# A hand-synchronised five-engine graph-attention layer with residual and layer norm: setup projections, chunked adjacency products and the pipelined epilogue

A Trainium2 kernel in raw Bass, reviewed for correctness before it was run.

## The reference

~~~python
import numpy as np
import jax
import jax.numpy as jnp
def _softmax(x, axis=-1):
    return jax.nn.softmax(x, axis=axis)
def _gelu(x):
    return jax.nn.gelu(x, approximate=True)
def _silu(x):
    return jax.nn.silu(x)
def _sigmoid(x):
    return jax.nn.sigmoid(x)
def _layernorm(x, axis=-1, eps=1e-05):
    m = jnp.mean(x, axis=axis, keepdims=True)
    v = jnp.var(x, axis=axis, keepdims=True)
    return (x - m) / jnp.sqrt(v + eps)
def _scatter_add(tgt, idx, src, axis=0):
    return tgt.at[idx].add(src)
def _segment_sum(src, seg, n):
    return jax.ops.segment_sum(src, seg, n)
kernel_name = 'mk_adj_resnorm_d1_adj_r2_9131c3'
def setup_inputs(seed: int=0):
    np.random.seed(seed)
    _w = jnp.asarray
    def _rec_inputs():
        import jax
        import jax.numpy as jnp
        _gk = jax.random.key(seed)
        x = -0.0005963 + 1.001 * jax.random.normal(jax.random.fold_in(_gk, 1), (2048, 256), jnp.float32)
        _a = jax.random.bernoulli(jax.random.fold_in(_gk, 2), 0.00390625, (2048, 2048))
        _af = _a.astype(jnp.float32)
        adj = _af
        return (x, adj)
    x, adj = _rec_inputs()
    def _L0_gnn_setup():
        import jax, jax.numpy as jnp
        import numpy as np
        N = 3072
        D_IN = 256
        D_OUT = 256
        DENSITY = 0.005
        key = jax.random.key(seed)
        ks = jax.random.split(key, 12)
        x = jax.random.normal(ks[0], (N, D_IN), dtype=jnp.float32)
        adj_a = (jax.random.uniform(ks[1], (N, N)) < DENSITY).astype(jnp.float32)
        adj_b = (jax.random.uniform(ks[2], (N, N)) < DENSITY).astype(jnp.float32)
        W_sa = jax.random.normal(ks[3], (D_IN, D_OUT), dtype=jnp.float32) * (1.414 / np.sqrt(D_IN + D_OUT))
        a_sa = jax.random.normal(ks[4], (1, 2 * D_OUT), dtype=jnp.float32) * (1.414 / np.sqrt(1 + 2 * D_OUT))
        stdv = 1.0 / np.sqrt(D_OUT)
        W_gcnb = jax.random.uniform(ks[5], (D_IN, D_OUT), minval=-stdv, maxval=stdv, dtype=jnp.float32)
        b_gcnb = jax.random.uniform(ks[6], (D_OUT,), minval=-stdv, maxval=stdv, dtype=jnp.float32)
        s = 1.0 / np.sqrt(2 * D_IN)
        Wa = jax.random.uniform(ks[7], (1, 2 * D_IN), minval=-s, maxval=s, dtype=jnp.float32)
        ba = jax.random.uniform(ks[8], (1,), minval=-s, maxval=s, dtype=jnp.float32)
        Wb = jax.random.uniform(ks[9], (1, 2 * D_IN), minval=-s, maxval=s, dtype=jnp.float32)
        bb = jax.random.uniform(ks[10], (1,), minval=-s, maxval=s, dtype=jnp.float32)
        return {'x': x, 'adj_a': adj_a, 'adj_b': adj_b, 'W_sa': W_sa, 'a_sa': a_sa, 'W_gcnb': W_gcnb, 'b_gcnb': b_gcnb, 'Wa': Wa, 'ba': ba, 'Wb': Wb, 'bb': bb}
    _L0_gnn_all = _L0_gnn_setup()
    _L0_gnn_in = {k: v for k, v in _L0_gnn_all.items() if k in ('W_sa', 'a_sa', 'W_gcnb', 'b_gcnb', 'Wa', 'ba', 'Wb', 'bb')}
    del _L0_gnn_all
    return {'x': x, 'adj': adj, 'L0_gnn_W_sa': _L0_gnn_in['W_sa'], 'L0_gnn_a_sa': _L0_gnn_in['a_sa'], 'L0_gnn_W_gcnb': _L0_gnn_in['W_gcnb'], 'L0_gnn_b_gcnb': _L0_gnn_in['b_gcnb'], 'L0_gnn_Wa': _L0_gnn_in['Wa'], 'L0_gnn_ba': _L0_gnn_in['ba'], 'L0_gnn_Wb': _L0_gnn_in['Wb'], 'L0_gnn_bb': _L0_gnn_in['bb']}
def reference(x, adj, L0_gnn_W_sa, L0_gnn_a_sa, L0_gnn_W_gcnb, L0_gnn_b_gcnb, L0_gnn_Wa, L0_gnn_ba, L0_gnn_Wb, L0_gnn_bb):
    import jax
    import jax.numpy as jnp
    def _L0_gnn_ref(x, adj_a, adj_b, W_sa, a_sa, W_gcnb, b_gcnb, Wa, ba, Wb, bb):
        import jax, jax.numpy as jnp
        import numpy as np
        N = 3072
        D_IN = 256
        D_OUT = 256
        DENSITY = 0.005
        type_sum_a = adj_a @ x
        type_sum_b = adj_b @ x
        attn_a = jax.nn.sigmoid(jnp.concatenate([type_sum_a, x], axis=1) @ Wa.T + ba)
        attn_b = jax.nn.sigmoid(jnp.concatenate([type_sum_b, x], axis=1) @ Wb.T + bb)
        h = x @ W_sa
        Hd = h.shape[1]
        s_left = h @ a_sa[0, :Hd]
        s_right = h @ a_sa[0, Hd:]
        scores = s_left[:, None] + s_right[None, :]
        e = jnp.where(adj_a != 0, jnp.exp(-jax.nn.leaky_relu(scores, 0.01)), 0.0)
        attn = e / (jnp.sum(e, axis=1, keepdims=True) + 1e-05)
        x_a = attn @ h
        x_b = adj_b @ (x @ W_gcnb) + b_gcnb
        return jax.nn.sigmoid(attn_a * x_a + attn_b * x_b)
    x = _layernorm(x + _L0_gnn_ref(x, adj, adj, L0_gnn_W_sa, L0_gnn_a_sa, L0_gnn_W_gcnb, L0_gnn_b_gcnb, L0_gnn_Wa, L0_gnn_ba, L0_gnn_Wb, L0_gnn_bb), axis=-1)
    return x
_drawn_inputs = setup_inputs
def setup_inputs(seed=0):
    import zlib
    import numpy as np
    out = dict(_drawn_inputs(seed))
    spreads = {}
    factors = {'L0_gnn_a_sa': 2.762, 'L0_gnn_b_gcnb': 8.0, 'L0_gnn_Wa': 2.769}
    for name, (base, spread) in spreads.items():
        noise = np.random.default_rng([zlib.crc32(name.encode()), seed]).standard_normal(out[name].shape)
        drawn = base * np.exp(spread * noise) if base else spread * noise
        out[name] = jnp.asarray(drawn.astype(out[name].dtype))
    for name, factor in factors.items():
        out[name] = (out[name] * factor).astype(out[name].dtype)
    return out
~~~

## The kernel

A first version; none has passed the check yet.

The kernel computes the two gates, the masked exponential attention and the GCN branch as three accumulated products per 128-row block. The leaky-ReLU exponential is split into two separable branches, selected by comparing `s_left` with `-s_right`. Adjacency rows arrive in 256-row chunks, are transposed on the tensor engine as the bf16 high halves of fp32 words, and are scaled by a power of two per source row. The right operands are kept as an fp16 high part plus an fp16 residual, so the products are close to fp32. Every engine runs its own loop, and explicit semaphores double-buffer chunks, banks and epilogue rows.

~~~python
from contextlib import ExitStack
import concourse.bass as bass
from concourse import mybir
P = 128
F32 = mybir.dt.float32
BF16 = mybir.dt.bfloat16
FP16 = mybir.dt.float16
I32 = mybir.dt.int32
ALU = mybir.AluOpType
ACT = mybir.ActivationFunctionType
AX_X = mybir.AxisListType.X
SLOPE = 0.01
DEN_EPS = 1e-5
LN_EPS = 1e-5
EXP_ROOM = 80.0
ROW_SIZE = 4096.0
EXPONENT = 0x7F800000
CHUNK_BLOCKS = 2
GROUP = 4
def build(nc, x, adj, w_sa, a_sa, w_gcnb, b_gcnb, wa, ba, wb, bb, out):
    n, d = x.shape
    T = n // P
    KH = d // P
    CI = CHUNK_BLOCKS * P
    CHUNKS = n // CI
    GROUPS = T // GROUP
    HC = d + 4
    GC = d + 2
    MC = d + 2
    LOOP_PAIRS = (CHUNKS - 2) // 2
    MATS = 3
    x_v = x.rearrange("(t p) d -> p t d", p=P)
    adj_v = adj.rearrange("(q p) m -> q p m", p=P)
    out_v = out.rearrange("(q p) d -> q p d", p=P)
    with ExitStack() as ctx:
        def sb(name, shape, dt):
            return ctx.enter_context(nc.sbuf_tensor(name, shape, dt))
        def sem(name):
            return ctx.enter_context(nc.semaphore(name))
        x_sb = sb("x_sb", [P, T, d], F32)
        adj_raw = sb("adj_raw", [P, 2, CHUNK_BLOCKS, n], F32)
        left = sb("left", [P, 2, MATS, T, CI], BF16)
        right = sb("right", [P, MATS, T, 2, MC], FP16)
        s_left_row = sb("s_left_row", [P, n], F32)
        hx = sb("hx", [P, T, HC], F32)
        gx = sb("gx", [P, T, GC], F32)
        w_all = sb("w_all", [P, KH, HC + GC], F32)
        b_bc = sb("b_bc", [P, d], F32)
        gate_b = sb("gate_b", [P, 2], F32)
        xT = sb("xT", [P, 2, d], F32)
        ident_f = sb("ident_f", [P, P], F32)
        ident_b = sb("ident_b", [P, P], BF16)
        ones = sb("ones", [P, P], F32)
        diag = sb("diag", [P, GROUP, P], F32)
        row_max = sb("row_max", [P, T, 2], F32)
        row_top = sb("row_top", [P, T], F32)
        row_pow = sb("row_pow", [P, T], F32)
        row_inv = sb("row_inv", [P, T], F32)
        s_clip = sb("s_clip", [P, 2, T], F32)
        s_neg = sb("s_neg", [P, T], F32)
        u_raw = sb("u_raw", [P, 2, T], F32)
        p_raw = sb("p_raw", [P, 2, T], F32)
        p_top = sb("p_top", [P, 2, T], BF16)
        p_gate = sb("p_gate", [P, 2, T], F32)
        p_rec = sb("p_rec", [P, 2, T], F32)
        p_rest = sb("p_rest", [P, 2, T], F32)
        scale = sb("scale", [P, MATS, T], F32)
        uv = sb("uv", [P, T, 2], F32)
        gate_x = sb("gate_x", [P, T, 2], F32)
        z = sb("z", [P, 2, 2], F32)
        attn = sb("attn", [P, 2, 2], F32)
        den_b = sb("den_b", [P, 2, 1], F32)
        den = sb("den", [P, 2, 1], F32)
        rden = sb("rden", [P, 2, 1], F32)
        alpha = sb("alpha", [P, 2, 2], F32)
        xb = sb("xb", [P, 2, d], F32)
        mix = sb("mix", [P, 2, d], F32)
        y = sb("y", [P, 2, d], F32)
        stats = sb("stats", [P, 2, 6], F32)
        mean_var = sb("mean_var", [P, 2, 2], F32)
        var_eps = sb("var_eps", [P, 2, 1], F32)
        minus_half = sb("minus_half", [P, 1], F32)
        rstd = sb("rstd", [P, 2, 1], F32)
        y_out = sb("y_out", [P, 2, d], F32)
        a_bc = y[:, :, :].rearrange("p b d -> p (b d)")
        a_prod = mix[:, 0, :]
        tp_bank = [ctx.enter_context(nc.psum_tensor(f"tp_bank{i}", [P, 512], F32)) for i in range(2)]
        acc = [ctx.enter_context(nc.psum_tensor(f"acc{i}", [P, 512], F32)) for i in range(2 * MATS)]
        h_bank, g_bank, s_bank = acc[0:2], acc[2:4], acc[4:6]
        w_loaded = sem("w_loaded")
        small_loaded = sem("small_loaded")
        x_loaded = [sem(f"x_loaded{g}") for g in range(GROUPS)]
        adj_loaded = [sem(f"adj_loaded{i}") for i in range(2)]
        consts_zeroed = sem("consts_zeroed")
        consts_ready = sem("consts_ready")
        w_vecs_ready = sem("w_vecs_ready")
        xT_in_psum = sem("xT_in_psum")
        xT_ready = sem("xT_ready")
        hg_in_psum = sem("hg_in_psum")
        hg_copied = sem("hg_copied")
        row_max_ready = sem("row_max_ready")
        cols = sem("cols")
        exps_ready = sem("exps_ready")
        scale_ready = sem("scale_ready")
        high_ready = sem("high_ready")
        low_ready = sem("low_ready")
        diag_ready = sem("diag_ready")
        s_row_in_psum = sem("s_row_in_psum")
        s_row_ready = sem("s_row_ready")
        adjT_in_psum = sem("adjT_in_psum")
        a_ready = sem("a_ready")
        gates_ready = sem("gates_ready")
        bc_ready = sem("bc_ready")
        sums_ready = sem("sums_ready")
        sums_read = sem("sums_read")
        z_ready = sem("z_ready")
        attn_ready = sem("attn_ready")
        den_b_ready = sem("den_b_ready")
        den_ready = sem("den_ready")
        rden_ready = sem("rden_ready")
        alpha_ready = sem("alpha_ready")
        xb_gated_ready = sem("xb_gated_ready")
        mix_b_ready = sem("mix_b_ready")
        sig_ready = sem("sig_ready")
        y_ready = sem("y_ready")
        stats_ready = sem("stats_ready")
        mean_var_ready = sem("mean_var_ready")
        var_eps_ready = sem("var_eps_ready")
        rstd_ready = sem("rstd_ready")
        out_ready = sem("out_ready")
        out_stored = [sem(f"out_stored{b}") for b in range(2)]
        def adj_bf16(par, b, t):
            words = adj_raw[:, par, b, :].bitcast(BF16).rearrange("p (m two) -> p m two", two=2)
            return words[:, t * P:(t + 1) * P, 1]
        def is_first(c):
            return isinstance(c, int) and c == 0
        def tp_slot(g, u):
            bank = tp_bank[g % 2][:, :].bitcast(BF16)
            return bank[:, u * CI:(u + 1) * CI]
        block = ctx.enter_context(nc.Block())
        @block.sync
        def _(sp):
            def load_adj(c, par):
                for b in range(CHUNK_BLOCKS):
                    sp.dma_start(adj_raw[:, par, b, :], adj_v[bass.ds(c * CHUNK_BLOCKS + b, 1), :, :]
                                 .rearrange("q p m -> p (q m)")).then_inc(adj_loaded[par], 16)
            def store_chunk(c):
                for b in range(CHUNK_BLOCKS):
                    sp.wait_ge(out_ready, c * CHUNK_BLOCKS + b + 1)
                    sp.dma_start(out_v[bass.ds(c * CHUNK_BLOCKS + b, 1), :, :].rearrange("q p d -> p (q d)"),
                                 y_out[:, b, :]).then_inc(out_stored[b], 16)
            def step(c, par, load):
                if load:
                    sp.wait_ge(adjT_in_psum, (c + 2) * GROUPS)
                    load_adj(c + 3, 1 - par)
                store_chunk(c)
            for g in range(GROUPS):
                sp.dma_start(x_sb[:, g * GROUP:(g + 1) * GROUP, :],
                             x_v[:, g * GROUP:(g + 1) * GROUP, :]).then_inc(x_loaded[g], 16)
            load_adj(0, 0)
            load_adj(1, 1)
            sp.wait_ge(adjT_in_psum, GROUPS)
            load_adj(2, 0)
            with sp.Fori(0, (CHUNKS - 4) // 2) as k:
                for par in range(2):
                    step(2 * k + par, par, True)
            for c in range(CHUNKS - 4, CHUNKS):
                step(c, c % 2, c + 3 < CHUNKS)
            for b in range(CHUNK_BLOCKS):
                sp.wait_ge(out_stored[b], 16 * CHUNKS)
        @block.tensor
        def _(pe):
            pe.wait_ge(consts_ready, 3)
            def transpose_x(t):
                if t % GROUP == 0:
                    pe.wait_ge(x_loaded[t // GROUP], 16)
                if t >= 2:
                    pe.wait_ge(xT_ready, t - 1)
                for k in range(KH):
                    mm = nc.tensor.transpose(tp_bank[t % 2][:, k * P:(k + 1) * P],
                                             x_sb[:, t, k * P:(k + 1) * P], ident_f[:, :])
                mm.then_inc(xT_in_psum, 1)
            def project(t):
                pe.wait_ge(xT_ready, t + 1)
                if t >= 2:
                    pe.wait_ge(hg_copied, t - 1)
                for bank, c0, c1 in ((h_bank, 0, HC), (g_bank, HC, HC + GC)):
                    for k in range(KH):
                        mm = nc.tensor.matmul(bank[t % 2][:, 0:c1 - c0], xT[:, t % 2, k * P:(k + 1) * P],
                                              w_all[:, k, c0:c1], start=(k == 0), stop=(k == KH - 1))
                mm.then_inc(hg_in_psum, 1)
            transpose_x(0)
            pe.wait_ge(w_loaded, 16 * 6)
            pe.wait_ge(w_vecs_ready, 2 * KH)
            for t in range(T):
                if t + 1 < T:
                    transpose_x(t + 1)
                project(t)
            def transpose_group(c, par, rnd, g, first=False):
                if g == 0:
                    pe.wait_ge(adj_loaded[par], 16 * CHUNK_BLOCKS * rnd)
                if first and g < 2:
                    pe.wait_ge(xT_ready, T)
                else:
                    pe.wait_ge(a_ready, c * GROUPS + g - 1)
                for u in range(GROUP):
                    for b in range(CHUNK_BLOCKS):
                        mm = nc.tensor.transpose(tp_slot(g, u)[:, b * P:(b + 1) * P],
                                                 adj_bf16(par, b, g * GROUP + u), ident_b[:, :])
                mm.then_inc(adjT_in_psum, 1)
            for g in range(GROUPS):
                transpose_group(0, 0, 1, g, first=True)
            for g in range(GROUPS):
                pe.wait_ge(diag_ready, GROUP * (g + 1))
                if g >= 2:
                    pe.wait_ge(s_row_ready, g - 1)
                nc.tensor.matmul(s_bank[g % 2][:, :], ones[:, :], diag[:, :, :].rearrange("p a b -> p (a b)"),
                                 start=True, stop=True).then_inc(s_row_in_psum, 1)
            def product(c, par, b, m, first):
                for t in range(T):
                    g = t // GROUP
                    if b == 0 and t % GROUP == 0:
                        if m == 0:
                            pe.wait_ge(a_ready, c * GROUPS + g + 1)
                        else:
                            pe.wait_ge(bc_ready, 2 * (c * GROUPS + g) + m)
                    if first:
                        pe.wait_ge(high_ready, m * T + t + 1)
                        pe.wait_ge(low_ready, m * T + t + 1)
                    for half in range(2):
                        mm = nc.tensor.matmul(acc[b * MATS + m][:, 0:MC],
                                              left[:, par, m, t, b * P:(b + 1) * P],
                                              right[:, m, t, half, :],
                                              start=(t == 0 and half == 0), stop=(t == T - 1 and half == 1))
                return mm
            def step(k, par, nxt, first=False):
                c = 2 * k + par
                for b in range(CHUNK_BLOCKS):
                    q = c * CHUNK_BLOCKS + b
                    for m in range(MATS):
                        if b == 0 and nxt:
                            transpose_group(c + 1, 1 - par, k + par + 1, m)
                            if m == MATS - 1:
                                transpose_group(c + 1, 1 - par, k + par + 1, GROUPS - 1)
                        if m == 0:
                            if first:
                                pe.wait_ge(hg_copied, T)
                                pe.wait_ge(s_row_ready, GROUPS)
                            else:
                                pe.wait_ge(sums_read, q - 1)
                        mm = product(c, par, b, m, first and b == 0)
                    mm.then_inc(sums_ready, 1)
            step(0, 0, True, first=True)
            step(0, 1, True)
            with pe.Fori(1, LOOP_PAIRS) as k:
                for par in range(2):
                    step(k, par, True)
            step(LOOP_PAIRS, 0, True)
            step(LOOP_PAIRS, 1, False)
        @block.scalar
        def _(act):
            act.dma_start(w_all[:, :, 0:d], w_sa.rearrange("(k p) n -> p k n", p=P)).then_inc(w_loaded, 16)
            act.dma_start(w_all[:, :, HC:HC + d], w_gcnb.rearrange("(k p) n -> p k n", p=P)).then_inc(w_loaded, 16)
            act.dma_start(a_bc, a_sa[0, :].partition_broadcast(P)).then_inc(small_loaded, 16)
            for row, c1, c2 in ((wa, HC + d, d + 2), (wb, HC + d + 1, d + 3)):
                for half, col in ((0, c1), (1, c2)):
                    act.dma_start(w_all[:, :, col:col + 1],
                                  row[0:1, half * d:(half + 1) * d].rearrange("a (k p) -> p k a", p=P),
                                  allow_slow_non_contiguous=True).then_inc(w_loaded, 16)
            act.dma_start(b_bc[:, :], b_gcnb.partition_broadcast(P)).then_inc(small_loaded, 16)
            act.dma_start(gate_b[:, 0:1], ba.partition_broadcast(P)).then_inc(small_loaded, 16)
            act.dma_start(gate_b[:, 1:2], bb.partition_broadcast(P)).then_inc(small_loaded, 16)
            def copy_xT(t):
                act.wait_ge(xT_in_psum, t + 1)
                if t >= 2:
                    act.wait_ge(hg_in_psum, t - 1)
                nc.scalar.activation(xT[:, t % 2, :], tp_bank[t % 2][:, 0:d], ACT.Copy).then_inc(xT_ready, 1)
            def copy_hg(t):
                act.wait_ge(hg_in_psum, t + 1)
                nc.scalar.activation(hx[:, t, :], h_bank[t % 2][:, 0:HC], ACT.Copy)
                nc.scalar.activation(gx[:, t, :], g_bank[t % 2][:, 0:GC], ACT.Copy).then_inc(hg_copied, 1)
            copy_xT(0)
            for t in range(T):
                if t + 1 < T:
                    copy_xT(t + 1)
                copy_hg(t)
            act.wait_ge(cols, 1)
            nc.scalar.activation(u_raw[:, 0, :], s_clip[:, 0, :], ACT.Exp, scale=-1.0)
            nc.scalar.activation(u_raw[:, 1, :], hx[:, :, d], ACT.Exp, scale=-SLOPE)
            nc.scalar.activation(p_raw[:, 0, :], hx[:, :, d + 1], ACT.Exp, scale=-SLOPE)
            nc.scalar.activation(p_raw[:, 1, :], s_clip[:, 1, :], ACT.Exp, scale=-1.0).then_inc(exps_ready, 1)
            def copy_a(c, par, g, recycled=True):
                if g == 0 and recycled:
                    act.wait_ge(sums_ready, (c - 1) * CHUNK_BLOCKS)
                act.wait_ge(adjT_in_psum, c * GROUPS + g + 1)
                for u in range(GROUP):
                    t = g * GROUP + u
                    op = nc.scalar.activation(left[:, par, 0, t, :], tp_slot(g, u), ACT.Copy,
                                              scale=row_pow[:, t:t + 1])
                op.then_inc(a_ready, 1)
            def high(m, t):
                src = gx[:, t, :] if m == 0 else hx[:, t, 0:d]
                dst = right[:, m, t, 0, 0:GC if m == 0 else d]
                nc.scalar.activation(dst, src, ACT.Copy, scale=scale[:, m, t:t + 1]).then_inc(high_ready, 1)
            act.wait_ge(scale_ready, 1)
            for t in range(T):
                high(0, t)
                if t % GROUP == GROUP - 1:
                    copy_a(0, 0, t // GROUP, recycled=False)
            for g in range(GROUPS):
                act.wait_ge(s_row_in_psum, g + 1)
                nc.scalar.activation(s_left_row[:, g * 512:(g + 1) * 512], s_bank[g % 2][:, :],
                                     ACT.Copy).then_inc(s_row_ready, 1)
            act.wait_ge(scale_ready, 2)
            for m in (1, 2):
                for t in range(T):
                    high(m, t)
            def epilogue(c, b):
                q = c * CHUNK_BLOCKS + b
                act.wait_ge(z_ready, q + 1)
                nc.scalar.activation(attn[:, b, :], z[:, b, :], ACT.Sigmoid).then_inc(attn_ready, 1)
                act.wait_ge(attn_ready, q + 1)
                nc.scalar.activation(xb[:, b, :], xb[:, b, :], ACT.Copy,
                                     scale=attn[:, b, 1:2]).then_inc(xb_gated_ready, 1)
                act.wait_ge(sums_read, q + 1)
                nc.scalar.activation(mix[:, b, :], mix[:, b, :], ACT.Sigmoid).then_inc(sig_ready, 1)
            def step(c, par, nxt, recycled=True):
                if nxt:
                    for g in range(GROUPS):
                        copy_a(c + 1, 1 - par, g, recycled)
                for b in range(CHUNK_BLOCKS):
                    epilogue(c, b)
            step(0, 0, True, recycled=False)
            step(1, 1, True)
            with act.Fori(1, LOOP_PAIRS) as k:
                for par in range(2):
                    step(2 * k + par, par, True)
            step(CHUNKS - 2, 0, True)
            step(CHUNKS - 1, 1, False)
        @block.vector
        def _(dve):
            dve.wait_ge(small_loaded, 16 * 4)
            dve.wait_ge(w_loaded, 16 * 6)
            done = 0
            for k in range(KH):
                for side in range(2):
                    if done:
                        dve.wait_ge(w_vecs_ready, done)
                    nc.vector.tensor_tensor_reduce(out=a_prod, in0=w_all[:, k, 0:d],
                                                   in1=a_bc[:, side * d:(side + 1) * d], scale=1.0, scalar=0.0,
                                                   op0=ALU.mult, op1=ALU.add,
                                                   accum_out=w_all[:, k, d + side:d + side + 1]
                                                   ).then_inc(w_vecs_ready, 1)
                    done += 1
            for t in range(T):
                dve.wait_ge(hg_copied, t + 1)
                nc.vector.tensor_reduce(row_max[:, t, 0:1], hx[:, t, 0:d], AX_X, ALU.max,
                                        apply_absolute_value=True)
                nc.vector.tensor_reduce(row_max[:, t, 1:2], gx[:, t, :], AX_X, ALU.max,
                                        apply_absolute_value=True).then_inc(row_max_ready, 1)
            nc.vector.tensor_scalar(s_clip[:, :, :], hx[:, :, d:d + 2].rearrange("p t s -> p s t"),
                                    -EXP_ROOM, EXP_ROOM, ALU.max, ALU.min).then_inc(cols, 1)
            dve.wait_ge(row_max_ready, T)
            nc.vector.scalar_tensor_tensor(out=row_top[:, :], in0=row_max[:, :, 0], scalar=1.0,
                                           in1=row_max[:, :, 1], op0=ALU.max, op1=ALU.max).then_inc(cols, 1)
            nc.vector.tensor_scalar(s_neg[:, :], hx[:, :, d + 1], -1.0, None, ALU.mult)
            dve.wait_ge(cols, 2)
            nc.vector.tensor_scalar(row_pow[:, :].bitcast(I32), row_top[:, :].bitcast(I32), EXPONENT, None,
                                    ALU.bitwise_and).then_inc(cols, 1)
            dve.wait_ge(cols, 3)
            nc.vector.tensor_scalar(row_inv[:, :].bitcast(I32), row_pow[:, :].bitcast(I32), EXPONENT, None,
                                    ALU.bitwise_xor).then_inc(cols, 1)
            dve.wait_ge(cols, 4)
            nc.vector.tensor_scalar(scale[:, 0, :], row_inv[:, :], ROW_SIZE / 2, None,
                                    ALU.mult).then_inc(scale_ready, 1)
            dve.wait_ge(exps_ready, 1)
            nc.vector.tensor_copy(p_top[:, :, :], p_raw[:, :, :]).then_inc(cols, 1)
            dve.wait_ge(cols, 5)
            nc.vector.tensor_copy(p_gate[:, :, :], p_top[:, :, :]).then_inc(cols, 1)
            dve.wait_ge(cols, 6)
            nc.vector.reciprocal(p_rec[:, :, :], p_gate[:, :, :]).then_inc(cols, 1)
            dve.wait_ge(cols, 7)
            nc.vector.tensor_tensor(p_rest[:, :, :], p_raw[:, :, :], p_rec[:, :, :], ALU.mult).then_inc(cols, 1)
            dve.wait_ge(cols, 8)
            dve.wait_ge(scale_ready, 1)
            for m in (1, 2):
                op = nc.vector.tensor_tensor(scale[:, m, :], p_rest[:, m - 1, :], scale[:, 0, :], ALU.mult)
            op.then_inc(scale_ready, 1)
            nc.vector.tensor_scalar(uv[:, :, :], u_raw[:, :, :].rearrange("p s t -> p t s"), 1.0 / ROW_SIZE, None,
                                    ALU.mult)
            for s in range(2):
                nc.vector.tensor_scalar(gate_x[:, :, s:s + 1], hx[:, :, d + 2 + s:d + 3 + s], gate_b[:, s:s + 1],
                                        None, ALU.add)
            dve.wait_ge(scale_ready, 2)
            for m in (1, 2):
                op = nc.vector.tensor_copy(right[:, m, :, 0, d], scale[:, m, :])
            op.then_inc(cols, 1)
            nc.vector.memset(right[:, 1:3, :, :, d + 1:d + 2], 0.0)
            dve.wait_ge(cols, 9)
            for m in (1, 2):
                nc.vector.tensor_tensor(right[:, m, :, 1, d], scale[:, m, :], right[:, m, :, 0, d], ALU.subtract)
            for g in range(GROUPS):
                if g >= 1:
                    dve.wait_ge(s_row_in_psum, g)
                for u in range(GROUP):
                    t = g * GROUP + u
                    nc.vector.tensor_scalar(diag[:, u, :], ident_f[:, :], hx[:, t, d:d + 1], None,
                                            ALU.mult).then_inc(diag_ready, 1)
            def low(m, t):
                src = gx[:, t, :] if m == 0 else hx[:, t, 0:d]
                width = GC if m == 0 else d
                dve.wait_ge(high_ready, m * T + t + 1)
                nc.vector.scalar_tensor_tensor(out=right[:, m, t, 1, 0:width], in0=src,
                                               scalar=scale[:, m, t:t + 1], in1=right[:, m, t, 0, 0:width],
                                               op0=ALU.mult, op1=ALU.subtract).then_inc(low_ready, 1)
            def gate_group(c, par, g, recycled=True):
                if g == 0 and recycled:
                    dve.wait_ge(sums_ready, (c - 1) * CHUNK_BLOCKS)
                n_group = c * GROUPS + g
                s_row = s_left_row[:, bass.ds(c * CI, CI)]
                for m, cmp in ((1, ALU.is_lt), (2, ALU.is_ge)):
                    for u in range(GROUP):
                        t = g * GROUP + u
                        op = nc.vector.tensor_scalar(left[:, par, m, t, :], s_row, s_neg[:, t:t + 1],
                                                     p_gate[:, m - 1, t:t + 1], cmp, ALU.mult)
                    op.then_inc(gates_ready, 1)
                dve.wait_ge(a_ready, n_group + 1)
                for m in (1, 2):
                    dve.wait_ge(gates_ready, 2 * n_group + m)
                    grp = left[:, par, m, g * GROUP:(g + 1) * GROUP, :].rearrange("p t i -> p (t i)")
                    a_grp = left[:, par, 0, g * GROUP:(g + 1) * GROUP, :].rearrange("p t i -> p (t i)")
                    nc.vector.tensor_tensor(grp, grp, a_grp, ALU.mult).then_inc(bc_ready, 1)
            def epilogue(c, b):
                q = c * CHUNK_BLOCKS + b
                acc_a, acc_b, acc_c = acc[b * MATS:(b + 1) * MATS]
                dve.wait_ge(sums_ready, q + 1)
                uv_q = uv[:, bass.ds(q, 1), :].rearrange("p q s -> p (q s)")
                gate_q = gate_x[:, bass.ds(q, 1), :].rearrange("p q s -> p (q s)")
                nc.vector.scalar_tensor_tensor(out=z[:, b, :], in0=acc_a[:, d:d + 2], scalar=1.0 / ROW_SIZE,
                                               in1=gate_q, op0=ALU.mult, op1=ALU.add)
                nc.vector.tensor_tensor(den_b[:, b, :], acc_b[:, d:d + 1], uv_q[:, 1:2],
                                        ALU.mult).then_inc(den_b_ready, 1)
                nc.vector.scalar_tensor_tensor(out=xb[:, b, :], in0=acc_a[:, 0:d], scalar=1.0 / ROW_SIZE,
                                               in1=b_bc[:, :], op0=ALU.mult, op1=ALU.add).then_inc(z_ready, 1)
                dve.wait_ge(den_b_ready, q + 1)
                nc.vector.scalar_tensor_tensor(out=den[:, b, :], in0=acc_c[:, d:d + 1], scalar=uv_q[:, 0:1],
                                               in1=den_b[:, b, :], op0=ALU.mult, op1=ALU.add).then_inc(den_ready, 1)
                dve.wait_ge(den_ready, 2 * q + 1)
                nc.vector.tensor_scalar(den[:, b, :], den[:, b, :], DEN_EPS, None, ALU.add).then_inc(den_ready, 1)
                dve.wait_ge(den_ready, 2 * q + 2)
                nc.vector.reciprocal(rden[:, b, :], den[:, b, :]).then_inc(rden_ready, 1)
                dve.wait_ge(rden_ready, q + 1)
                dve.wait_ge(attn_ready, q + 1)
                nc.vector.tensor_scalar(alpha[:, b, :], uv_q, rden[:, b, :], attn[:, b, 0:1], ALU.mult,
                                        ALU.mult).then_inc(alpha_ready, 1)
                dve.wait_ge(alpha_ready, q + 1)
                dve.wait_ge(xb_gated_ready, q + 1)
                nc.vector.scalar_tensor_tensor(out=mix[:, b, :], in0=acc_b[:, 0:d], scalar=alpha[:, b, 1:2],
                                               in1=xb[:, b, :], op0=ALU.mult,
                                               op1=ALU.add).then_inc(mix_b_ready, 1)
                dve.wait_ge(mix_b_ready, q + 1)
                nc.vector.scalar_tensor_tensor(out=mix[:, b, :], in0=acc_c[:, 0:d], scalar=alpha[:, b, 0:1],
                                               in1=mix[:, b, :], op0=ALU.mult, op1=ALU.add).then_inc(sums_read, 1)
                dve.wait_ge(y_ready, q + 1)
                nc.vector.bn_stats(stats[:, b, :], y[:, b, :]).then_inc(stats_ready, 1)
                if b > 0 or not is_first(c):
                    normalise(c, b - 1) if b > 0 else normalise(c - 1, CHUNK_BLOCKS - 1)
                else:
                    dve.wait_ge(stats_ready, q + 1)
                nc.vector.bn_aggr(mean_var[:, b, :], stats[:, b, :]).then_inc(mean_var_ready, 1)
                dve.wait_ge(mean_var_ready, q + 1)
                nc.vector.tensor_scalar(var_eps[:, b, :], mean_var[:, b, 1:2], LN_EPS, None,
                                        ALU.add).then_inc(var_eps_ready, 1)
            def normalise(c, b, more=True):
                q = c * CHUNK_BLOCKS + b
                if more:
                    dve.wait_ge(stats_ready, q + 2)
                dve.wait_ge(rstd_ready, q + 1)
                if not is_first(c):
                    dve.wait_ge(out_stored[b], 16 * c)
                nc.vector.tensor_scalar(y_out[:, b, :], y[:, b, :], mean_var[:, b, 0:1], rstd[:, b, :],
                                        ALU.subtract, ALU.mult).then_inc(out_ready, 1)
            def step(c, par, nxt, recycled=True):
                if nxt:
                    for g in range(GROUPS):
                        gate_group(c + 1, 1 - par, g, recycled)
                for b in range(CHUNK_BLOCKS):
                    epilogue(c, b)
            for t in range(T):
                low(0, t)
            dve.wait_ge(s_row_ready, GROUPS)
            for g in range(GROUPS):
                gate_group(0, 0, g, recycled=False)
            for m in (1, 2):
                for t in range(T):
                    low(m, t)
            step(0, 0, True, recycled=False)
            step(1, 1, True)
            with dve.Fori(1, LOOP_PAIRS) as k:
                for par in range(2):
                    step(2 * k + par, par, True)
            step(CHUNKS - 2, 0, True)
            step(CHUNKS - 1, 1, False)
            normalise(CHUNKS - 1, CHUNK_BLOCKS - 1, more=False)
        @block.gpsimd
        def _(pool):
            nc.gpsimd.memset(ident_f[:, :], 0.0).then_inc(consts_zeroed, 1)
            nc.gpsimd.memset(ident_b[:, :], 0.0).then_inc(consts_zeroed, 1)
            nc.gpsimd.memset(minus_half[:, :], -0.5)
            nc.gpsimd.memset(ones[:, :], 1.0).then_inc(consts_ready, 1)
            pool.wait_ge(consts_zeroed, 2)
            for m in (ident_f, ident_b):
                nc.gpsimd.affine_select(out=m[:, :], in_=m[:, :], compare_op=ALU.not_equal, fill=1.0, base=0,
                                        pattern=[[-1, P]], channel_multiplier=1).then_inc(consts_ready, 1)
            def finish(c, b, recycled):
                q = c * CHUNK_BLOCKS + b
                pool.wait_ge(sig_ready, q + 1)
                if recycled:
                    pool.wait_ge(out_ready, q - 1)
                nc.gpsimd.tensor_tensor(y[:, b, :], x_sb[:, bass.ds(q, 1), :].rearrange("p q d -> p (q d)"),
                                        mix[:, b, :], ALU.add).then_inc(y_ready, 1)
                pool.wait_ge(var_eps_ready, q + 1)
                nc.gpsimd.tensor_tensor(rstd[:, b, :], var_eps[:, b, :], minus_half[:, :],
                                        ALU.pow).then_inc(rstd_ready, 1)
            for b in range(CHUNK_BLOCKS):
                finish(0, b, False)
            with pool.Fori(1, CHUNKS) as c:
                for b in range(CHUNK_BLOCKS):
                    finish(c, b, True)
_INS = ["x", "adj", "L0_gnn_W_sa", "L0_gnn_a_sa", "L0_gnn_W_gcnb", "L0_gnn_b_gcnb",
        "L0_gnn_Wa", "L0_gnn_ba", "L0_gnn_Wb", "L0_gnn_bb"]
def kernel(**inputs):
    import numpy as _np
    import concourse.bacc as _bacc
    from concourse import mybir as _mybir
    from concourse.bass_utils import run_bass_kernel_spmd as _run
    nc = _bacc.Bacc("TRN2", target_bir_lowering=False, num_devices=1)
    arrays, args = {}, []
    for name in _INS:
        a = _np.ascontiguousarray(inputs[name])
        arrays[f"in_{name}_dram"] = a
        args.append(nc.dram_tensor(f"in_{name}_dram", a.shape, _mybir.dt.from_np(a.dtype), kind="ExternalInput").ap())
    o = nc.dram_tensor("out_dram", tuple(inputs["x"].shape), _mybir.dt.float32, kind="ExternalOutput").ap()
    build(nc, *args, o)
    r = _run(nc, [arrays], core_ids=[0])
    return r.results[0]["out_dram"]
~~~

## The check

The check is the build for the chip, then a run in the instruction-level simulator with its race detector on. The run must end, and the outputs must be finite and agree with the reference within bounds. The ways it can end:

A. it passes
B. a data race: two accesses to the same memory (SBUF, PSUM or DRAM) that nothing orders, a PSUM bank conflict among them
C. a semaphore race: a wait that different increments can meet, or an increment or clear that is not ordered with a wait and can change what the wait sees
D. deadlock or hang: instructions wait on each other for ever, whether the build finds the cycle, the simulator stops, or the run times out
E. NaN or inf turns up in an output or on the way
F. wrong values: finite, but they differ from the reference by more than the check allows
G. a read of memory that was never written or still holds another tile's data, or an access out of bounds
H. the build refuses the kernel: no space, an operand or instruction that the hardware rules do not allow, or a check of the builder such as low-precision accumulation
I. the chip stops the program with an error

## The review, before the run

With n=2048 and d=256: T=16, CHUNKS=8, GROUPS=4, LOOP_PAIRS=3.

**Space.** The SBUF tensors sum to about 209.7 KB per partition. The Trainium skill's SBUF page gives about 208 KiB (212,992 bytes) usable, so they fit with about 3 KB spare. PSUM uses 2 + 6 banks, exactly eight.

**Adjacency buffers.** SP loads chunk c+3 after `adjT_in_psum >= (c+2)*GROUPS`, so chunk c+1 of the same parity has been transposed. The PE waits for `16 * CHUNK_BLOCKS * rnd`. The `rnd` value `k+par+1` is right for chunks 1 to 7, the wait ending at 128. No later round is in flight at any such wait. Loads 0 to 7 are all issued, the last at c=4.

**Transpose banks.** Group N reuses bank N%2 after `a_ready >= N-1`. The first two groups wait for `xT_ready >= T` instead.

**Accumulators.** `sums_read >= q-1` means epilogue q-2 has finished with the same three banks. The setup aliases (`h_bank, g_bank, s_bank`) are closed by `hg_copied >= T` and `s_row_ready >= GROUPS`.

**left.** ACT and DVE both wait for `sums_ready >= (c-1)*2`, which is the end of chunk c-2. PE consumption follows `a_ready` and `bc_ready = 2*(4c+g)+m`, matching the increment order.

**right.** Columns 0 to 257 are written in both halves for all three matrices. The column-d and zero-column writes precede `low_ready` in DVE order.

**Same-engine reads.** `cols` counts 1 to 9 and each dependent step waits. `s_neg`, `uv` and `gate_x` carry no increment, but a later counted DVE instruction is waited on before they are read. `den`, `rden`, `alpha`, `mix` and `mean_var` each have a wait. `minus_half` has no increment of its own. The later `ones` memset feeds `consts_ready`, and that chain runs through the PE back to Pool.

**Epilogue reuse.** `y[b]` is rewritten after `out_ready >= q-1`. `y_out[b]` waits for `out_stored[b] >= 16*c`. `mix`, `xb`, `z`, `attn` and `var_eps` are covered by the previous row's waits. The `a_bc` and `a_prod` aliases die in setup.

**Deadlock.** In PE step c, transpose group 2 of chunk c+1 needs `copy_a(c+1,0)`. That needs chunk c-1's sums and ACT's epilogue c-1, both already reachable. DVE gates chunk c+1 before epilogue c; the PE supplies those transposes before finishing block 0, without needing epilogue c. SP's store of chunk c waits for epilogue (c+1,0), whose adjacency was loaded earlier. The final wait of 16*8 matches eight stores per b.

**Numerics.** `row_inv` is 2/row_pow through the exponent xor, so `scale[0]` is 4096/row_pow. Scaled values stay near or below 8192, inside fp16. `left` is exact: a bf16 factor times a power of two. The branch pairing is consistent: `is_lt` with the slope exponentials and uv[1], `is_ge` with uv[0]. Rows without edges give 0 times 1e5, which is finite. The transposed layout and the gate columns agree with the reference.

**Doubtful places.** The least trusted line is `scalar=uv_q[:, 0:1]` in the `den` instruction. Inside the loop q is a register value, so this is a pointer scalar at a dynamic address; every other pointer scalar is static. The PSUM and SBUF pages mention register-held start addresses for operands, but none settles this for pointer scalars.

Three lesser build risks follow:
- bf16 stationary against fp16 moving operands;
- `ALU.pow` on GpSimd;
- many distinct register wait values in the PE and DVE loop bodies.

Strided column writes into `right` by DVE run beside ACT's writes of columns 0 to 255. They are disjoint by element and would matter only to a detector that used bounding ranges.

No ordering or counting fault survives the trace, so what remains is builder acceptance.

A 54%, B 10%, C 4%, D 4%, E 2%, F 6%, G 2%, H 17%, I 1%.

Forecast: A.

## The result

The version passed the check.

## Why

The version passed, and no earlier try or run with a part removed is shown. The orderings below are therefore traced from the code, and every slip named is not run.

**Adjacency buffer.** SP loads chunk c+3 over chunk c+1, which has the same parity, after `sp.wait_ge(adjT_in_psum, (c + 2) * GROUPS)`. That count means chunk c+1 has been fully transposed. A wait of `(c + 1) * GROUPS` would let the DMA overwrite rows the PE still reads. The same gate keeps only one round per parity in flight, so `16 * CHUNK_BLOCKS * rnd` cannot be met early by a later round.

**Transpose banks.** Group N uses bank N%2. From group 2 on it waits for `a_ready` of N-1, so groups up to N-2 have been copied out. One count less would let a PE write run beside ACT's read of the same bank.

**Accumulators.** From block 2 on, block q waits for `sums_read >= q - 1`, so epilogue q-2 has read its banks for the last time. That epilogue increments on its last PSUM read, the one of `acc_c[:, 0:d]`. The other block parity uses the other three banks.

**left.** ACT and DVE wait for `sums_ready` of `(c - 1) * CHUNK_BLOCKS`. For chunk 2 the count is 2, both blocks of chunk 0, the previous user of that half. With it, the copies cannot overwrite operands of running matmuls.

**Order inside ACT and DVE steps.** DVE runs `gate_group(c + 1, ...)`, which waits for `a_ready`, before epilogue c. ACT runs `copy_a(c + 1, ...)`, which gives `a_ready`, before its own epilogue c. If ACT put its epilogue first, it would wait for `z_ready` from DVE's epilogue c. That epilogue stands after the gates, which would be waiting for ACT's later copies, so both would stop for ever.

**Store buffer.** `dve.wait_ge(out_stored[b], 16 * c)` means the store of chunk c-1 has landed before `y_out[b]` is rewritten. SP cannot issue store c before that normalise gives `out_ready`, so the count has one meaning.

**Loop trips.** DVE and ACT run chunks 0, 1, then k = 1, 2, then 6 and 7. The PE covers the same eight. SP runs four looped steps and four unrolled. Pool runs chunk 0 and then 1 to 7.

**Numbers.** The exponent xor gives 2/row_pow, so `scale[:, 0, :]` is 4096/row_pow. Row values then stay near or below 8192, inside fp16, and the fp16 residual is added as a second matmul. `left` holds a bf16 value times a power of two. The factor lost in rounding p to bf16 returns through `p_rest`. `adj_bf16` keeps only the high half of each fp32 word, which is exact because this `adj` holds only 0 and 1. The `is_lt` sums meet `uv_q[:, 1:2]` and the `is_ge` sums meet `uv_q[:, 0:1]`; swapping these would give wrong attention.

**What the pass settles.** The build took the dynamic-address pointer scalar `uv_q[:, 0:1]`, bf16 stationary with fp16 moving operands, and `ALU.pow` on GpSimd. It says nothing about unordered column writes into `right`, because they are ordered: ACT's `high(1, t)` stands after its waits on `s_row_in_psum`, whose matmuls wait on `diag_ready`, which DVE gives after it has written columns d and d+1.

**What it does not settle.** No run shows which waits are necessary, how close the error came to the bounds, or how the kernel behaves with a weighted adjacency.

## On a chip

The ScalarE page of the Trainium skill says activations are piecewise-cubic tables, with `exp` measured up to 165 ULP off. Nothing shown tells whether the simulator follows those tables, so the error on a chip stays open. Nothing shown records a chip run of the mixed bf16 and fp16 matmuls, the register-addressed pointer scalar or the GpSimd `pow` either.

## The review in hindsight

The forecast of A was right. What decided it was counting each reuse back to its last user: "`sums_read >= q-1` means epilogue q-2 has finished with the same three banks", the `sums_ready` gate on `left`, and the `rnd` waits up to 128. With these closed, only builder acceptance remained, and the review said so.

The place it trusted least, `scalar=uv_q[:, 0:1]` at a register address, was accepted, as were the other build risks it listed. Its remark that DVE's column writes into `right` run beside ACT's writes was mistaken: the chain through `diag_ready` and `s_row_in_psum` puts them before ACT's writes for m = 1 and 2.

Two steps were thinner than the rest. The deadlock paragraph calls ACT's epilogue c-1 "already reachable" without following it on. It leans on DVE, whose epilogues wait on Pool through `y_ready` and on SP through `out_stored`. The code closes this. Besides `out_ready` of chunk c-1, SP's step c-1 waits at most for chunk c to be transposed before it stores, and that is done before normalise of chunk c can start. Pool's sum for block q needs ACT's sigmoid of q and DVE's epilogue q-1, and neither stands behind DVE's wait for that sum.

The numerics paragraph also does not say that taking the high half of each adjacency word is exact because the entries are 0 or 1, and would not be for arbitrary fp32 weights. `setup_inputs` shows that they are.

## What to carry to other kernels

In a hand-synchronised double-buffered kernel, turn each wait count into the name of the last user it covers, and check that this user had the same parity. Check also that no later round can supply the count early, as the adjacency loads here are gated. Then lay the engines' steps side by side and check that each engine produces the next chunk's inputs before it waits on results that stand behind their consumption. Add up loop trips per engine when the loops are peeled differently.
